# A change to a kernel

A Trainium2 kernel in raw Bass. Each change is traced through the code before it is run; then its result is given, and at the end why.

## The inputs

The reference program's inputs, by name, type and shape:

~~~text
x: float32 [8, 256, 512]
ctx_2048: float32 [8, 256, 512]
L0_attn_Wq: float32 [512, 2048]
L0_attn_Wk: float32 [512, 512]
L0_attn_Wv: float32 [512, 512]
L0_attn_Wo: float32 [2048, 512]
L0_attn_bo: float32 [512]
L0_xattn_ssm_kernel: float32 [32, 512]
L0_xattn_D: float32 [32]
L0_ffn_w_gate_up: float32 [4096, 512]
L0_ffn_w_proj: float32 [512, 2048]
~~~

## The kernel

This version passes the check below. Parts that the changes do not touch are left out, as marked.

~~~python
import itertools
from contextlib import ExitStack
import concourse.bass as bass
import numpy as np
from concourse import mybir
F32 = mybir.dt.float32
F16 = mybir.dt.float16
BF16 = mybir.dt.bfloat16
I32 = mybir.dt.int32
ALU = mybir.AluOpType
ACT = mybir.ActivationFunctionType
AX_X = mybir.AxisListType.X
# ... lines 13 to 15 left out
B, S, D = 8, 256, 512
# ... lines 17 to 23 left out
UNITS = K_UNITS + NG
LATE = 3
EARLY = UNITS - LATE
KEY_UNITS = {0: 0, 5: 1}
QUERY_UNITS = {n: g for g, n in enumerate(n for n in range(UNITS) if n not in KEY_UNITS)}
UNIT_OF_KEYS = {j: n for n, j in KEY_UNITS.items()}
UNIT_OF_QUERIES = {g: n for n, g in QUERY_UNITS.items()}
CB = NH * DH // P
CAUSAL = S + P
HM, HD = 32, 8
ND = HD // 2
NP = HD * ND + HD // 2
WRAP = HD + ND - 1
LB = D // P
HID = 4 * D
HB = HID // P
GROUP = 64
AHEAD = 4
WQT = (2 * HID * D + D * HID) // (P * 512) // B
GUT = 2 * HID // P // B
LN_EPS = 1e-5
RMS_EPS = float(np.finfo(np.float32).eps)
ACT_SCALE = 2.0 ** 8
W_TOP = 2.0 ** 13
QK_DOWN = 2.0 ** -16
V_DOWN = 2.0 ** -17
SQ = 32
Q_PIECES, O_PIECES = 4, 8
O_SHIFT = 2
RING = 3
# ... lines 54 to 59 stand in the diff
SLOPES = [float(np.float32(2.0) ** np.float32(-(h + 1) * 8.0 / NH)) for h in range(NH)]
def decoder_layer(nc, x, ctx_pairs, wq, wk, wv, wo, bo, kern, dcoef, w_gu, w_p, rope_cos, rope_sin, key_bias, query_bias,
                  ident, out):
    x2_d = nc.dram_tensor("x2_scratch", (B * S, D), F32).ap()
    halves_d = nc.dram_tensor("unit_halves", (UNITS, 4, HALF, REP, S), F16).ap()
    kpad_d = nc.dram_tensor("kernel_padded", (HM, P + D), F32).ap()
    guq_d = nc.dram_tensor("gate_up_ternary", (2 * HID, D), BF16).ap()
    pq_d = nc.dram_tensor("proj_ternary", (D, HID), BF16).ap()
    x_t = x.rearrange("b (i p) d -> b p i d", p=P)
    x2_t = x2_d.rearrange("(b i p) d -> b p i d", i=TT, p=P)
    out_t = out.rearrange("b (i p) d -> b p i d", p=P)
    gu_t = w_gu.rearrange("(b i p) d -> b p i d", i=GUT, p=P)
    p_t = w_p.rearrange("(r p) (b d) -> b p r d", p=P, b=B)
    guq_t = guq_d.rearrange("(b i p) d -> b p i d", i=GUT, p=P)
    pq_t = pq_d.rearrange("(r p) (b d) -> b p r d", p=P, b=B)
    with ExitStack() as stack:
        def sem(name):
            return stack.enter_context(nc.semaphore(name))
        def sb_in(where):
            return lambda name, shape, dt=F32: where.enter_context(nc.sbuf_tensor(name, shape, dt))
        sb = sb_in(stack)
        bank = stack.enter_context(nc.psum_tensor("bank", [P, 8, 512], F32))
        ident_s = sb("ident_s", [P, P])
        ln_stats = sb("ln_stats", [P, TT, 6])
        ln_mv = sb("ln_mv", [P, TT, 2])
        ln2_mv = sb("ln2_mv", [P, B * TT, 2])
        x2_mv = sb("x2_mv", [P, TT, 2])
        ln_var = sb("ln_var", [P, TT])
        ln_rstd = sb("ln_rstd", [P, TT])
        exponent = sb("exponent", [P, 1])
        with ExitStack() as p1:
# ... lines 91 to 115 left out
            wmax = sb1("wmax", [P, SCALES])
            wmax_piece = sb1("wmax_piece", [P, O_PIECES])
            wtop = sb1("wtop", [P, SCALES])
            wpow = sb1("wpow", [P, SCALES])
# ... lines 120 to 154 left out
                sqsum = sb3("sqsum", [P, 2, 2 * S])
                sumT = sb3("sumT", [P, S])
                mean = sb3("mean", [P, S // SQ])
                rms = sb3("rms", [P, S // SQ])
                rmsT = sb3("rmsT", [P, S])
                ones = sb3("ones", [P, P])
                square = toep[:, 0:2, :]
                tail_hi, tail_lo = [guT[:, k, :].bitcast(F16).rearrange("p (c s) -> p c s", c=HB) for k in range(2)]
                hn_lo = kv[:].rearrange("p a c n -> p (a c n)").bitcast(F16)[:, 0:HB * S].rearrange("p (c s) -> p c s", c=HB)
        wq_raw = region_o[:].rearrange("p (k n) -> p k n", k=DB)
        wo_parts = region_o[:].bitcast(F16).rearrange("p (c v r n) -> p c v r n", v=2, c=O_PIECES, n=D)
        wo_hi = [wo_parts[:, c, 0] for c in range(O_PIECES)]
        wo_lo = [wo_parts[:, c, 1] for c in range(O_PIECES)]
        wo_slots = region_o[:].rearrange("p (c r n) -> p c r n", c=O_PIECES, n=D)
        wo_raw = ([wo_slots[:, c + O_SHIFT] for c in range(O_PIECES - O_SHIFT)]
                  + [wffn[:, 2 * c + 2:2 * c + 4, :] for c in range(O_SHIFT)])
        wk_raw = region_c[:, 0:DB * KV].rearrange("p (k n) -> p k n", k=DB)
        wv_raw = region_c[:, DB * KV:2 * DB * KV].rearrange("p (k n) -> p k n", k=DB)
        sc = region_c[:].rearrange("p (n c) -> p n c", n=3)
        sc_first = sc[:, :, 0:REP * S].rearrange("p n (h s) -> p n h s", h=REP)
        sc_second = sc[:, :, REP * S:].rearrange("p n (h s) -> p n h s", h=REP)
        bias_rows = slice(2 * HALF, 2 * HALF + BIAS_ROWS)
        biased = slice(0, 2 * HALF + BIAS_ROWS)
        key_bias_s = xres[:, 0, 0:S // 2].bitcast(F16)
        kpad = ctx_lo[0:HM, CB // 2:].rearrange("p c s -> p (c s)").bitcast(F32)[:, 0:P + D]
        early_squares = ctx_hi[:, CB // 2:].rearrange("p c s -> p (c s)").bitcast(F32).rearrange("p (n c) -> p n c", c=P)
        wo_square, wo_ones = wffn[:, 0, 0:P], wffn[:, 0, P:2 * P]
        wffn_parts = wffn[:].rearrange("p t n -> p (t n)").bitcast(BF16).rearrange("p (v t n) -> p v t n", v=2, t=WQT)
        w_by, w_ternary = wffn_parts[:, 0], wffn_parts[:, 1]
        CUT_SLOT = 2
        w_cut = sc[:, CUT_SLOT].bitcast(BF16).rearrange("p (t n) -> p t n", t=WQT)
        I_K, I_V, I_O = 0, 3, 6
        I_Q = (1, 2, 4, 5)
        TOP_AT = ((7, 0), (7, 1), (7, 2), (7, 3), (7, 0), (7, 1), (1, 0))
        q_cols = [slice(c * (NH * DH // Q_PIECES), (c + 1) * (NH * DH // Q_PIECES)) for c in range(Q_PIECES)]
        o_rows = [slice(c * (CB // O_PIECES), (c + 1) * (CB // O_PIECES)) for c in range(O_PIECES)]
        k_cols, v_cols = slice(NH * DH, NH * DH + KV), slice(NH * DH + KV, NH * DH + 2 * KV)
        WEIGHTS = {
            I_K: (wk_raw, w_hi[:, :, k_cols], w_lo[:, :, k_cols]),
# ... lines 194 to 199 stand in the diff
        ident_in = sem("ident_in")
        rope_in = sem("rope_in")
        kern_in = sem("kern_in")
        w_in = [sem(f"w_in{n}") for n in range(2 + Q_PIECES)]
        wo_in = [sem(f"wo_in{n}") for n in range(O_PIECES)]
        xin_in = sem("xin_in")
        xres_in = sem("xres_in")
        wffn_in = sem("wffn_in")
# ... lines 208 to 213 stand in the diff
        w_lo_done = sem("w_lo_done")
        wo_hi_done = sem("wo_hi_done")
        wo_lo_done = sem("wo_lo_done")
        undo_done = sem("undo_done")
        kpad_step = sem("kpad_step")
        kpad_stored = sem("kpad_stored")
        fills = sem("fills")
        ln_step = sem("ln_step")
        var_done = sem("var_done")
        rstd_done = sem("rstd_done")
        ln_done = sem("ln_done")
        t_filled = sem("t_filled")
        hT_hi_done = sem("hT_hi_done")
        hT_lo_done = sem("hT_lo_done")
        v_filled = sem("v_filled")
        unit_filled = sem("unit_filled")
        unit_turned = sem("unit_turned")
        unit_summed = sem("unit_summed")
        unit_hi_done = sem("unit_hi_done")
        unit_lo_done = sem("unit_lo_done")
        unit_stored = [sem(f"unit_stored{n}") for n in range(2)]
        unit_in = [sem(f"unit_in{n}") for n in range(UNITS)]
        v_ready = sem("v_ready")
        bias_in = sem("bias_in")
        bias_done = sem("bias_done")
        sc_filled = sem("sc_filled")
        tanh_done = sem("tanh_done")
        exp_done = sem("exp_done")
        masked = sem("masked")
# ... lines 243 to 331 left out
        def _(sp):
# ... lines 333 to 348 left out
            def load_piece(n, dst, src):
                sp.dma_start(dst, src).then_inc(w_in[n], 16)
            sp.dma_start(ident_s[:], ident).then_inc(ident_in, 16)
            load_x(0)
            wq_t = wq.rearrange("(k p) n -> p k n", p=P)
            load_piece(I_K, wk_raw, wk.rearrange("(k p) n -> p k n", p=P))
            load_piece(I_Q[0], wq_raw[:, :, q_cols[0]], wq_t[:, :, q_cols[0]])
# ... lines 356 to 358 left out
            load_piece(I_Q[1], wq_raw[:, :, q_cols[1]], wq_t[:, :, q_cols[1]])
            load_piece(I_V, wv_raw, wv.rearrange("(k p) n -> p k n", p=P))
            for c in range(2, Q_PIECES):
                load_piece(I_Q[c], wq_raw[:, :, q_cols[c]], wq_t[:, :, q_cols[c]])
# ... lines 363 to 475 left out
        def _(pe):
# ... lines 477 to 483 left out
            def turn(b, i, to=0):
                pe.wait_ge(ln_done, TT * b + i + 1)
                for k in range(DB):
                    mm = pe.transpose(bank[:, to + i, k * P:(k + 1) * P], xin[:, i, k * P:(k + 1) * P], ident_s[:])
# ... lines 488 to 491 left out
            def project(b, n, first=False, to=None):
                if n == 0:
                    pe.wait_ge(hT_lo_done, TT * (b + 1))
                elif to is not None and n == 2:
                    pe.wait_ge(unit_turned, UNITS * b + 1)
                elif first and n in (6, 7):
                    pe.wait_ge(v_ready, n - 5)
                elif first and n >= 8:
                    pe.wait_ge(unit_turned, n - 1)
                elif not first and 3 <= n < EARLY:
                    pe.wait_ge(unit_turned, UNITS * b + n - 2)
                elif not first and n >= EARLY + TT:
                    pe.wait_ge(unit_turned, UNITS * b + n - 1)
                elif not first and n >= EARLY:
                    pe.wait_ge(v_ready, TT * b + n - EARLY + 1)
                col = NH * DH + 2 * P * KEY_UNITS[n] if n in KEY_UNITS else 2 * P * QUERY_UNITS[n]
                if to is None:
                    to = FIRST_BANKS[n] if first else unit_bank(n)
                for t in range(2):
                    mm = feature_tile(bank[:, to, t * S:(t + 1) * S], col + t * P)
                mm.then_inc(unit_filled, 1)
# ... lines 513 to 541 left out
            def values(b, g, first):
# ... lines 543 to 547 left out
                if g == 1 and first:
                    pe.wait_ge(wscale_step, SCALE_STEPS * I_Q[3] + 1)
# ... lines 550 to 570 left out
            def filler(b, step):
                if step < TT:
                    project_values(b, step, False)
                elif step < TT + LATE:
                    project(b, EARLY + step - TT)
                else:
                    output(b, step - WO_AFTER)
            def attend(b):
# ... lines 579 to 586 left out
                        for i in range(TT):
                            turn(b + 1, i)
                left = range(STEPS - WO_AFTER, NG)
                for n in range(EARLY):
                    project(b + 1, n)
                    if n < len(left):
                        output(b, left[n])
            def turn_x2(n):
                pe.wait_ge(h2_done, n + 1)
                if n >= len(X2_BANKS):
                    pe.wait_ge(qT_free, n - len(X2_BANKS) + 1)
                for k in range(LB):
                    mm = pe.transpose(bank[:, x2_bank(n), k * P:(k + 1) * P], hbuf[:, n % (2 * TT), k * P:(k + 1) * P], ident_s[:])
                mm.then_inc(t2_filled, 1)
            def last_batch():
                b = B - 1
                for step in range(STEPS):
                    filler(b, step)
                    if step < NG:
                        scores(b, step)
                    if step >= 2:
                        values(b, step - 2, False)
                    if step == NG:
                        pe.wait_ge(tanh_done, NG * B)
                    for n in X2_AT[step] if step in X2_AT else ():
                        turn_x2(n)
                for g in range(STEPS - WO_AFTER, NG):
                    output(b, g)
                    for n in X2_AT[STEPS + g]:
                        turn_x2(n)
# ... lines 617 to 623 stand in the diff
            def first_batch():
                pe.wait_ge(ident_in, 16)
                for i in range(TT):
                    turn(0, i)
                pe.wait_ge(fills, 3)
                top(I_K)
# ... lines 630 to 651 stand in the diff
                for step in range(2, STEPS):
                    if step == 3:
                        pe.wait_ge(w_lo_done, I_Q[3] + 1)
                    if 3 <= step < 5:
                        project(0, step + 5, True)
                    if step < NG:
                        scores(0, step, True)
                    values(0, step - 2, True)
                    if 6 <= step < 6 + len(AHEAD_BANKS):
                        project(1, step - 6, to=AHEAD_BANKS[step - 6])
                    if step == 5:
                        pe.wait_ge(unit_turned, UNITS)
                        for i in range(TT):
                            turn(1, i, WO_BANKS[0])
                    if step == NG:
                        pe.wait_ge(tanh_done, NG)
                        top(I_O)
                for n in range(len(AHEAD_BANKS), EARLY):
                    project(1, n)
                    if n == 3:
                        pe.wait_ge(unit_turned, UNITS + len(AHEAD_BANKS))
                    for g in range(2 * (n - 3), 2 * (n - 2)):
                        pe.wait_ge(wo_lo_done, g + 1)
                        output(0, g)
            first_batch()
            with pe.Fori(1, B - 1) as b:
                attend(b)
            last_batch()
            def convolve(h, n):
                p = n % 2
# ... lines 682 to 704 left out
            def turn_out(b, to=OUT):
                if to == OUT:
                    pe.wait_ge(staged, b + 1)
                for i in range(TT):
                    if to == FIRST_OUT:
                        pe.wait_ge((first_staged, staged)[i], 1)
                    for k in range(LB):
                        mm = pe.transpose(bank[:, to + i, k * P:(k + 1) * P], stage[:, k, i * P:(i + 1) * P], ident_s[:])
                    mm.then_inc(to_filled, 1)
            def turn_h3(b, to=OUT):
                for i in range(TT):
                    pe.wait_ge(h3_done, TT * b + i + 1)
                    for k in range(DB):
                        mm = pe.transpose(bank[:, to + i, k * P:(k + 1) * P], hbuf[:, i, k * P:(k + 1) * P], ident_s[:])
# ... lines 719 to 739 left out
            def down(b, last=False, tail=False):
                hi, lo, to = (tail_hi, tail_lo, 6) if tail else (hn_hi, hn_lo, 4)
                for c in range(HB):
# ... lines 743 to 748 left out
                    for i in range(TT) if not tail or c < TAIL_BOTH else ():
                        pe.matmul(bank[:, to + i, :], hi[:, c, i * P:(i + 1) * P], pT[:, c, :], start=(c == 0), stop=False)
# ... lines 751 to 754 left out
                for i in range(TT) if tail else ():
                    for c in range(TAIL_BOTH, HB):
                        pe.matmul(bank[:, to + i, :], hi[:, c, i * P:(i + 1) * P], pT[:, c, :], start=False, stop=False)
# ... lines 758 to 785 left out
        def _(act):
            def high(b, i, at=0):
                act.wait_ge(t_filled, TT * b + i + 1)
                act.activation(hT_hi[:, :, i * P:(i + 1) * P], bank[:, at + i, :].rearrange("p (k s) -> p k s", k=DB),
                               ACT.Copy, scale=ACT_SCALE).then_inc(hT_hi_done, 1)
            def take_values(b, i):
                act.wait_ge(v_filled, TT * b + i + 1)
                act.activation(v1[:, i, :, 0:DH], bank[:, WO_BANKS[i], :].rearrange("p (g c) -> p g c", g=NG),
                               ACT.Copy, scale=V_DOWN).then_inc(v_ready, 1)
            def high_weight(n):
                raw, hi, _ = WEIGHTS[n]
                act.wait_ge(wscale_step, SCALE_STEPS * (n + 1))
                act.activation(hi, raw, ACT.Copy, scale=wscale[:, n:n + 1]).then_inc(w_hi_done, 1)
            def high_wo(c):
                if c == 0:
                    act.wait_ge(wscale_step, SCALE_STEPS * (I_O + 1))
# ... lines 802 to 804 left out
                act.activation(wo_hi[c], wo_raw[c], ACT.Copy, scale=wscale[:, I_O:I_O + 1]).then_inc(wo_hi_done, 1)
# ... lines 806 to 812 left out
            def high_ctx(b, g, first):
# ... lines 814 to 816 left out
                act.activation(ctx_hi[:, 2 * g:2 * g + 2, :], ctx32[:, g % 2], ACT.Copy).then_inc(ctx_hi_done, 1)
            def high_unit(b, n, first=False):
                act.wait_ge(unit_summed, UNITS * b + n + 1)
                if n >= 2 or not first:
                    act.wait_ge(unit_stored[n % 2], 16 * (STORES * b + n // 2))
                act.copy(halves[:, n % 2, 0], parts[:, n % RING, 0]).then_inc(unit_hi_done, 1)
# ... lines 823 to 831 left out
            def soften(b, g):
                s = sc[:, g % 3]
                act.wait_ge(sc_filled, NG * b + g + 1)
                act.activation(s.rearrange("p (n c) -> p n c", n=3), bank[:, 0:3, :], ACT.Tanh,
                               scale=cap_scale[:, g // 2:g // 2 + 1]).then_inc(tanh_done, 1)
                act.wait_ge(tanh_done, NG * b + g + 1)
                act.activation(s, s, ACT.Exp, scale=CAP).then_inc(exp_done, 1)
            def attend(b):
                for step in range(STEPS):
# ... lines 841 to 853 left out
                    if 2 <= step < 2 + LATE:
                        high_unit(b, EARLY + step - 2)
# ... lines 856 to 858 left out
                for n in range(EARLY):
                    high_unit(b + 1, n)
# ... lines 861 to 867 left out
                heads = slice(n % TT * (HM // TT), (n % TT + 1) * (HM // TT))
                dst = qT[:, :, n // TT, heads, :]
                act.copy(dst[:, :, :, 0:HD], src)
                act.copy(dst[:, :, :, HD:WRAP], src[:, :, :, 0:WRAP - HD]).then_inc(qT_free, 1)
            def last_batch():
                b = B - 1
                for step in range(STEPS):
                    if step == CUT_SLOT:
                        act.wait_ge(quant_step, QUANT_STEPS * (b - 1) + DIGITS)
                    if step < NG:
                        soften(b, step)
                    if step < TT:
                        take_values(b, step)
                    if step >= 2:
                        take_sums(b, step - 2, False)
                    if step >= 3:
                        high_ctx(b, step - 3, False)
                    if 2 <= step < 2 + LATE:
                        high_unit(b, EARLY + step - 2)
                    if step == 5:
                        round_share(b)
                    if step == 7:
                        for part in range(2):
                            spread(b, gthr, w_by, THRESHOLDS, part)
                    for n in X2_AT[step] if step in X2_AT else ():
                        take_x2(n)
                high_ctx(b, NG - 1, False)
                for g in range(STEPS - WO_AFTER, NG):
                    for n in X2_AT[STEPS + g]:
# ... lines 897 to 912 stand in the diff
                act.wait_ge(fills, 3)
                take_values(0, 0)
                high_unit(0, 4, True)
                soften(0, 1)
                take_values(0, 1)
                high_unit(0, 5, True)
                high_weight(I_Q[3])
                high_unit(0, 6, True)
                for step in range(2, STEPS):
                    if step < NG:
                        soften(0, step)
                    take_sums(0, step - 2, True)
                    if step >= 3:
                        high_ctx(0, step - 3, True)
                    if step == 5:
                        for i in range(TT):
                            high(1, i, WO_BANKS[0])
                    if 7 <= step < 7 + len(AHEAD_BANKS):
                        high_unit(1, step - 7)
                    if step < 5:
                        high_unit(0, step + 5, True)
                    if step == 3:
                        round_share(0)
                    if step == NG + 1:
                        for c in range(O_SHIFT):
                            high_wo(c)
                high_ctx(0, NG - 1, True)
                high_wo(O_SHIFT)
                for n in range(len(AHEAD_BANKS), EARLY):
# ... lines 942 to 944 left out
                    high_unit(1, n)
# ... lines 946 to 968 left out
            def high3(b, p, at=OUT):
                for i in range(TT):
                    act.wait_ge(t3_filled, TT * b + i + 1)
                    act.activation(h3_hi[:, p, :, i * P:(i + 1) * P], bank[:, at + i, :].rearrange("p (k s) -> p k s", k=DB),
                                   ACT.Copy, scale=ACT_SCALE).then_inc(h3_hi_done, 1)
            def square_of(b, p, n, first):
# ... lines 975 to 977 left out
                act.activation(square[:, n % 2], hid[:, p, 2 * n:2 * n + 2, :].rearrange("p a s -> p (a s)"),
                               ACT.Square).then_inc(square_done, 1)
            def high_hidden(b, p, q, hi=hn_hi):
                act.wait_ge(hn_done, 4 * b + q + 1)
                act.copy(hi[:, 4 * q:4 * q + 4, :], hid[:, p, 4 * q:4 * q + 4, :]).then_inc(hn_hi_done, 1)
            def ffn(b, p, first=False, last=False):
# ... lines 984 to 986 left out
                for n in range(HB // 2):
                    act.wait_ge(up_filled, HB // 2 * b + n + 1)
                    act.activation(silu[:, n % 2], bank[:, n % 2, :], ACT.Silu, scale=1.0 / ACT_SCALE).then_inc(silu_done, 1)
# ... lines 990 to 1018 left out
        def _(dve):
# ... lines 1020 to 1023 left out
            def standardise(dst, src, i, n, done):
                dve.wait_ge(rstd_done, n + 1)
                dve.tensor_scalar(dst, src, ln_mv[:, i, 0:1], ln_rstd[:, i:i + 1], ALU.subtract, ALU.mult).then_inc(done, 1)
# ... lines 1027 to 1033 left out
            def low(b, i, at=0):
                dve.wait_ge(hT_hi_done, TT * b + i + 1)
                dve.scalar_tensor_tensor(hT_lo[:, :, i * P:(i + 1) * P], bank[:, at + i, :].rearrange("p (k s) -> p k s", k=DB),
                                         ACT_SCALE, hT_hi[:, :, i * P:(i + 1) * P], ALU.mult, ALU.subtract
                                         ).then_inc(hT_lo_done, 1)
            def rotate(b, n, first=False, to=None):
                if to is None:
                    to = FIRST_BANKS[n] if first else unit_bank(n)
                src = bank[:, to, :].rearrange("p (a s) -> p a s", a=2)
                slot = parts[:, n % RING]
                dve.wait_ge(unit_filled, UNITS * b + n + 1)
                if n >= RING or not first:
                    dve.wait_ge(unit_lo_done, UNITS * b + n - RING + 1 if n >= RING else UNITS * b)
                dve.tensor_tensor(slot[:, 0], src, cos_s[:].unsqueeze(1).to_broadcast([P, 2, S]), ALU.mult)
                dve.tensor_tensor(slot[:, 1], src[:, ::-1, :], sin_s[:], ALU.mult).then_inc(unit_turned, 1)
            def normalise(b, g, first):
                n = NG * b + g + 1
                if g or not first:
                    dve.wait_ge(pv_free, 2 * (NG * b + g))
                dve.wait_ge(sums_copied, n)
                dve.transpose(rsumT[:], rsum[:]).then_inc(rsum_turned, 1)
                dve.wait_ge(rsum_turned, n)
                dve.reciprocal(rinv[:], rsumT[:].rearrange("p (n c) -> p n c", c=SQ)[:, :, 0]).then_inc(rsum_inverted, 1)
                dve.wait_ge(rsum_inverted, n)
                dve.transpose(rsumT[:], rinv[:].unsqueeze(2).to_broadcast([P, 2 * S // SQ, SQ])).then_inc(rsum_done, 1)
                dve.wait_ge(rsum_done, n)
                if g >= 2:
                    dve.wait_ge(ctx_lo_done, NG * b + g - 1)
                elif g == 0 and not first:
                    dve.wait_ge(x2_ready, TT * b)
                for o in range(2):
                    rows = slice(o * DH, (o + 1) * DH)
                    dve.tensor_tensor(ctx32[rows, g % 2].rearrange("p h s -> p (h s)"), bank[0:DH, pv_bank(g, o), :],
                                      rsumT[rows], ALU.mult).then_inc(pv_free, 1)
            def output(b, i, dst=None):
                if i == 0:
                    dve.wait_ge(xres_in, 16 * (b + 1))
                dve.wait_ge(wo_filled, TT * b + i + 1)
                scratch = ctx32[:].rearrange("p a h s -> p (a h s)")[:, i * D:(i + 1) * D]
                dve.scalar_tensor_tensor(scratch, bank[:, WO_BANKS[i], :], undo_o[:], bo_s[:], ALU.mult, ALU.add
                                         ).then_inc(wo_undone, 1)
                dve.wait_ge(wo_undone, TT * b + i + 1)
                dve.tensor_tensor(xres[:, i, :] if dst is None else dst, xres[:, i, :], scratch, ALU.add).then_inc(x2_ready, 1)
            def largest(n):
                dve.wait_ge(w_in[n], 16)
# ... lines 1079 to 1085 stand in the diff
                where, part = TOP_AT[n]
                step = SCALE_STEPS * n
# ... lines 1088 to 1098 stand in the diff
                dve.tensor_scalar(wscale[:, one], winv[:, one], W_TOP, None, ALU.mult).then_inc(wscale_step, 1)
            def low_weight(n):
                raw, hi, lo = WEIGHTS[n]
                dve.wait_ge(w_hi_done, n + 1)
                dve.scalar_tensor_tensor(lo, raw, wscale[:, n:n + 1], hi, ALU.mult, ALU.subtract).then_inc(w_lo_done, 1)
            def lay_bias(c):
                by = 1.0 / (QK_DOWN * ACT_SCALE * W_TOP) ** 2
                q, one = slice(I_Q[c], I_Q[c] + 1), slice(c, c + 1)
                dve.wait_ge(wscale_step, SCALE_STEPS * (I_Q[c] + 1))
                dve.tensor_scalar(cap_scale[:, one], wpow[:, I_K:I_K + 1], wpow[:, q], by / (DH ** 0.5 * CAP),
                                  ALU.mult, ALU.mult).then_inc(undo_done, 1)
                dve.tensor_scalar(dist_scale[:, one], winv[:, I_K:I_K + 1], winv[:, q], 1.0 / (by * BIAS_SCALE),
                                  ALU.mult, ALU.mult).then_inc(undo_done, 1)
                if c == 0:
                    dve.wait_ge(consts_in, 16 * N_CONST)
                dve.wait_ge(undo_done, 2 * (c + 1))
                dve.tensor_scalar(k_low[bias_rows, 2 * c:2 * c + 2], key_bias_s[bias_rows].unsqueeze(1).to_broadcast([BIAS_ROWS, 2, S]),
                                  dist_scale[bias_rows, one], None, ALU.mult).then_inc(bias_done, 1)
            def largest_of_wo(c):
                dve.wait_ge(wo_in[c], 16)
                dve.tensor_reduce(wmax_piece[:, c:c + 1], wo_raw[c], AX_XY, ALU.max, apply_absolute_value=True
                                  ).then_inc(wpiece_done, 1)
                if c == O_PIECES - 1:
                    dve.wait_ge(wpiece_done, O_PIECES)
                    dve.tensor_reduce(wmax[:, I_O:I_O + 1], wmax_piece[:], AX_X, ALU.max).then_inc(wmax_done, 1)
                    square(I_O)
            def low_wo(c):
                dve.wait_ge(wo_hi_done, c + 1)
                dve.scalar_tensor_tensor(wo_lo[c], wo_raw[c], wscale[:, I_O:I_O + 1], wo_hi[c], ALU.mult, ALU.subtract
                                         ).then_inc(wo_lo_done, 1)
# ... lines 1129 to 1133 left out
            def find_thresholds(f):
# ... lines 1135 to 1139 left out
                dve.tensor_scalar(gscale[:], gsum[:], 1.0 / GROUP, 1e-8, ALU.mult, ALU.max).then_inc(quant_step, 1)
                dve.wait_ge(quant_step, base + 2)
                dve.tensor_scalar(gthr[:], gscale[:], 257.0 / 512.0, None, ALU.mult).then_inc(quant_step, 1)
                dve.wait_ge(quant_step, base + 3)
                cut = gthr[:].bitcast(I32)
                dve.tensor_scalar(cut, cut, -0x10000, None, ALU.bitwise_and).then_inc(quant_step, 1)
# ... lines 1146 to 1156 left out
            def scale_digits(f, part, direct=None):
                base = QUANT_STEPS * f + DIGITS
                dve.wait_ge(quant_step, base + part)
                if direct is not None:
                    digits = w_ternary.rearrange("p t (n c) -> p t n c", c=GROUP)
                    dve.tensor_tensor(digits, digits, direct, ALU.mult).then_inc(quant_step, 1)
                elif part == 0:
                    dve.wait_ge(spread_done, 4 * f + 4)
                    dve.tensor_tensor(w_ternary, w_ternary, w_by, ALU.mult).then_inc(quant_step, 1)
# ... lines 1166 to 1169 left out
            def low_unit(b, n):
                dve.wait_ge(unit_hi_done, UNITS * b + n + 1)
                dve.tensor_tensor(halves[:, n % 2, 1], parts[:, n % RING, 0], halves[:, n % 2, 0], ALU.subtract
                                  ).then_inc(unit_lo_done, 1)
            def attend(b):
                for step in range(STEPS):
                    if step == 0:
                        find_below(b - 1)
                    if 2 <= step < 2 + LATE:
                        rotate(b, EARLY + step - 2)
# ... lines 1180 to 1191 left out
                    if 2 <= step < 2 + LATE:
                        low_unit(b, EARLY + step - 2)
# ... lines 1194 to 1198 left out
                for n in range(EARLY):
                    rotate(b + 1, n)
                    if n:
                        low_unit(b + 1, n - 1)
# ... lines 1203 to 1206 left out
                low_unit(b + 1, EARLY - 1)
            def standardise_x2(n):
# ... lines 1209 to 1215 left out
                dve.tensor_scalar(hbuf[:, n % (2 * TT), :], x2r[:, n, :], ln2_mv[:, n, 0:1], ln2_rstd[:, n:n + 1],
                                  ALU.subtract, ALU.mult).then_inc(h2_done, 1)
            def last_batch():
                b = B - 1
                for step in range(STEPS):
# ... lines 1221 to 1225 left out
                    if 2 <= step < 2 + LATE:
                        rotate(b, EARLY + step - 2)
                    if step >= 2:
                        normalise(b, step - 2, False)
                    if 2 <= step < 2 + LATE:
                        low_unit(b, EARLY + step - 2)
                    if step == 2:
                        statistics_of_x2(b - 1, 2 * TT * b)
                    if step == 6:
                        find_thresholds(b)
                    if step == 7:
                        for n in range(4):
                            standardise_x2(n)
                    if step == NG:
                        for n in range(4, 6):
                            standardise_x2(n)
                        find_above(b, w_by)
                    if step == NG + 1:
                        for n in range(6, 10):
                            standardise_x2(n)
                find_below(b, w_by)
                for n in range(10, X2_EARLY):
                    standardise_x2(n)
                scale_digits(b, 0, gscale[:].unsqueeze(3).to_broadcast([P, WQT, 512 // GROUP, GROUP]))
                scale_digits(b, 1)
                for i in range(TT):
                    output(b, i, x2r[:, X2_EARLY + i, :])
                for i in range(TT):
                    dve.wait_ge(x2_ready, TT * b + i + 1)
                    n = X2_EARLY + i
                    statistics(x2r[:, n, :], i, (2 * B - 1) * TT + i, ln2_mv[:, n, :])
                for n in range(X2_EARLY, B * TT):
                    standardise_x2(n)
                scale_digits(b, 2)
            def first_batch():
                prepare(0, 0)
                dve.wait_ge(ident_in, 16)
# ... lines 1263 to 1302 stand in the diff
                rotate(0, 7, True)
                low_unit(0, 6)
                for step in range(2, STEPS):
                    if 3 <= step < 5:
                        rotate(0, step + 5, True)
                    if step == 4:
                        prepared(1)
                    normalise(0, step - 2, True)
                    if step == 5:
                        for i in range(TT):
                            low(1, i, WO_BANKS[0])
                    if step == 3:
                        prepare(1, TT)
                    if step < 5:
                        low_unit(0, step + 5)
                    if step < Q_PIECES:
                        lay_bias(step)
                    for c in {4: (0, 1), 5: (2, 3), 6: (4, 5), 7: (6, 7)}.get(step, ()):
                        largest_of_wo(c)
                    if 6 <= step < 6 + len(AHEAD_BANKS):
                        rotate(1, step - 6, to=AHEAD_BANKS[step - 6])
                    if 7 <= step < 7 + len(AHEAD_BANKS):
                        low_unit(1, step - 7)
                    if step == NG:
                        find_scale(I_O)
                        dve.wait_ge(wscale_step, SCALE_STEPS * I_O + 3)
                        dve.tensor_scalar(undo_o[:], wpow[:, I_V:I_V + 1], wpow[:, I_O:I_O + 1],
                                          1.0 / (ACT_SCALE * W_TOP * W_TOP * V_DOWN), ALU.mult, ALU.mult).then_inc(undo_done, 1)
                    if step == NG + 1:
# ... lines 1332 to 1334 left out
                for n in range(len(AHEAD_BANKS), EARLY):
                    rotate(1, n)
# ... lines 1337 to 1339 left out
                    if n > len(AHEAD_BANKS):
                        low_unit(1, n - 1)
# ... lines 1342 to 1347 left out
                low_unit(1, EARLY - 1)
# ... lines 1349 to 1365 left out
            def mix_behind(h, p, b):
# ... lines 1367 to 1370 left out
                dve.tensor_tensor(windows(slots, behind + 1, [[HD + 1, ND - 1], [1, HD]]), windows(y, HD, [[HD, ND - 1], [1, HD]]),
                                  same, ALU.mult)
                opposite = windows(y, ND * HD, [[1, ND]])
                dve.tensor_tensor(windows(slots, behind, [[HD + 1, ND]]), opposite, windows(q, ND, [[1, ND]]), ALU.mult)
                dve.tensor_tensor(windows(slots, HD * HD - ND, [[1, ND]]), opposite, windows(q, 0, [[1, ND]]), ALU.mult)
            def mix_ahead(h, p, b):
                y, q, slots = views(h, p, b)
                ahead = [[HD, ND], [1, HD]]
                return dve.tensor_tensor(windows(slots, 0, ahead), windows(y, 0, ahead), windows(q, 0, [[1, ND], [1, HD]]), ALU.mult)
# ... lines 1380 to 1405 left out
            def low3(b, p, at=OUT):
                for i in range(TT):
                    dve.wait_ge(h3_hi_done, TT * b + i + 1)
                    dve.scalar_tensor_tensor(h3_lo[:, p, :, i * P:(i + 1) * P], bank[:, at + i, :].rearrange("p (k s) -> p k s", k=DB),
                                             ACT_SCALE, h3_hi[:, p, :, i * P:(i + 1) * P], ALU.mult, ALU.subtract
                                             ).then_inc(h3_lo_done, 1)
            def gated(b, p, n):
                dve.wait_ge(silu_done, HB // 2 * b + n + 1)
                dve.scalar_tensor_tensor(hid[:, p, 2 * n:2 * n + 2, :].rearrange("p a s -> p (a s)"), bank[:, 2 + n % 2, :],
                                         1.0 / ACT_SCALE, silu[:, n % 2], ALU.mult, ALU.mult).then_inc(hid_done, 1)
            def mean_square(b, at=4):
# ... lines 1417 to 1419 left out
                dve.tensor_scalar(mean[:], sumT[:].rearrange("p (n c) -> p n c", c=SQ)[:, :, 0], 1.0 / (HID * ACT_SCALE ** 2),
                                  RMS_EPS / ACT_SCALE ** 2, ALU.mult, ALU.add).then_inc(mean_done, 1)
# ... lines 1422 to 1424 left out
            def scaled(b, p, q):
# ... lines 1426 to 1429 left out
                dve.tensor_tensor(h, h, rmsT[:].unsqueeze(1).to_broadcast([P, 4, S]), ALU.mult).then_inc(hn_done, 1)
            def low_hidden(b, p, q, hi=hn_hi, lo=hn_lo):
                dve.wait_ge(hn_hi_done, 4 * b + q + 1)
                rows = slice(4 * q, 4 * q + 4)
                dve.tensor_tensor(lo[:, rows, :], hid[:, p, rows, :], hi[:, rows, :], ALU.subtract).then_inc(hn_lo_done, 1)
            def finish(b, at=4):
                for i in range(TT):
                    tok = x2r[:, bass.ds(TT * b + i, 1), :].rearrange("p a d -> p (a d)")
                    dve.wait_ge(down_filled, TT * b + i + 1)
                    dve.scalar_tensor_tensor(tok, bank[:, at + i, :], 1.0 / ACT_SCALE, tok, ALU.mult, ALU.add).then_inc(y_done, 1)
# ... lines 1440 to 1462 left out
            one, others = slice(0, LB * B, B), slice(1, LB * B)
            mix_behind(HM - 1, 1, one)
            dve.wait_ge(mix_done, HM - 1)
            mix_ahead(HM - 1, 1, one).then_inc(first_mixed, 1)
            dve.wait_ge(first_mixed, 1)
            gather(HM - 1, 1, one, terms=HD)
            gather(HM - 2, 0, one).then_inc(first_mixed, 1)
# ... lines 1470 to 1494 left out
        def _(pool):
# ... lines 1496 to 1531 left out
            def products(n):
# ... lines 1533 to 1536 left out
                pool.tensor_tensor(kv[:, p, :, 0:ND * HD].rearrange("p c (n r) -> p c n r", r=HD), here, ahead, ALU.mult)
                pool.tensor_tensor(kv[:, p, :, ND * HD:NP], c[:, :, 0:ND], c[:, :, ND:HD], ALU.mult).then_inc(kv_ready, 1)
# ... lines 1539 to 1678 left out
~~~

## The check

Each version is built for the chip and then run in the instruction-level simulator with its race detector on. The run must end, and the outputs must be finite and agree with the reference within bounds. A version can fail by a data race, a semaphore race, a deadlock, NaN or inf, wrong values, a read of memory that it has not written, or a refusal by the build. The simulator fills memory that was never written with NaN and refuses most reads of bytes that still belong to an earlier tile.

## Change 1, to the kernel above

~~~diff
--- before.py
+++ after.py
@@ -54,6 +54,7 @@
 BIAS_SCALE = 2.0 ** 8
 BIAS_ROWS = 6
 W_FLOOR = 2.0 ** -3
+ROOT_BIAS = 2.0 ** 64
 SCALES = 2 + Q_PIECES + 1
 SCALE_STEPS = 5
 CAP = 30.0
@@ -194,6 +195,7 @@
             I_V: (wv_raw, w_hi[:, :, v_cols], w_lo[:, :, v_cols]),
             **{n: (wq_raw[:, :, c], w_hi[:, :, c], w_lo[:, :, c]) for n, c in zip(I_Q, q_cols)},
         }
+        BY_ROWS = range(I_K + 1, I_O)
         def square_and_ones(n):
             return (early_squares[:, n], early_squares[:, SCALES]) if n != I_O else (wo_square, wo_ones)
         consts_in = sem("consts_in")
@@ -208,6 +210,8 @@
         wpiece_done = sem("wpiece_done")
         wmax_done = sem("wmax_done")
         squared = sem("squared")
+        row_summed = sem("row_summed")
+        row_squared = sem("row_squared")
         top_filled = sem("top_filled")
         wscale_step = sem("wscale_step")
         w_hi_done = sem("w_hi_done")
@@ -617,7 +621,10 @@
             def top(n):
                 where, part = TOP_AT[n]
                 square, ones = square_and_ones(n)
-                pe.wait_ge(squared, n + 1)
+                if n in BY_ROWS:
+                    pe.wait_ge(row_squared, n)
+                else:
+                    pe.wait_ge(squared, 1 if n == I_K else 2)
                 if n == I_O:
                     pe.wait_ge(fills, 4)
                 pe.matmul(bank[:, where, part * P:(part + 1) * P], ones, square, start=True, stop=True).then_inc(top_filled, 1)
@@ -630,22 +637,22 @@
                 top(I_Q[0])
                 pe.wait_ge(w_lo_done, I_K + 1)
                 project(0, 0, True)
+                top(I_Q[1])
                 pe.wait_ge(w_lo_done, I_Q[0] + 1)
                 project(0, 1, True)
-                top(I_Q[1])
+                top(I_V)
                 project(0, 2, True)
+                top(I_Q[2])
                 pe.wait_ge(w_lo_done, I_Q[1] + 1)
-                project(0, 3, True)
-                top(I_V)
+                for n in range(3, 5):
+                    project(0, n, True)
+                top(I_Q[3])
                 scores(0, 0, True)
-                for n in range(4, 6):
-                    project(0, n, True)
-                top(I_Q[2])
+                project(0, 5, True)
                 pe.wait_ge(w_lo_done, I_V + 1)
                 project_values(0, 0, True)
                 scores(0, 1, True)
                 project_values(0, 1, True)
-                top(I_Q[3])
                 pe.wait_ge(w_lo_done, I_Q[2] + 1)
                 for n in range(6, 8):
                     project(0, n, True)
@@ -897,16 +904,28 @@
                         take_x2(n)
                 for n in range(X2_EARLY, B * TT):
                     take_x2(n)
+            def sum_rows(n):
+                raw, hi, _ = WEIGHTS[n]
+                act.wait_ge(w_in[n], 16)
+                act.activation(hi, raw, ACT.Square, accum_out=wmax[:, n:n + 1]).then_inc(row_summed, 1)
+                act.wait_ge(row_summed, n)
+                act.activation(square_and_ones(n)[0], ident_s[:], ACT.Copy, scale=wmax[:, n:n + 1]).then_inc(row_squared, 1)
             def first_batch():
-                high_weight(I_K)
+                act.wait_ge(ident_in, 16)
+                sum_rows(I_Q[0])
                 for i in range(TT):
                     high(0, i)
+                high_weight(I_K)
                 high_weight(I_Q[0])
-                for n in range(2):
-                    high_unit(0, n, True)
+                sum_rows(I_Q[1])
+                sum_rows(I_V)
                 high_weight(I_Q[1])
+                sum_rows(I_Q[2])
+                high_unit(0, 0, True)
+                sum_rows(I_Q[3])
+                high_unit(0, 1, True)
+                high_weight(I_V)
                 high_unit(0, 2, True)
-                high_weight(I_V)
                 soften(0, 0)
                 high_unit(0, 3, True)
                 high_weight(I_Q[2])
@@ -1079,7 +1098,7 @@
                 dve.tensor_reduce(wmax[:, n:n + 1], WEIGHTS[n][0], AX_XY, ALU.max, apply_absolute_value=True).then_inc(wmax_done, 1)
                 square(n)
             def square(n):
-                dve.wait_ge(wmax_done, n + 1)
+                dve.wait_ge(wmax_done, 1 if n == I_K else 2)
                 dve.tensor_scalar(square_and_ones(n)[0], ident_s[:], wmax[:, n:n + 1], None, ALU.mult).then_inc(squared, 1)
             def find_scale(n):
                 one = slice(n, n + 1)
@@ -1088,11 +1107,17 @@
                 dve.wait_ge(top_filled, n + 1)
                 dve.tensor_reduce(wtop[:, one], bank[:, where, part * P:(part + 1) * P], AX_X, ALU.max).then_inc(wscale_step, 1)
                 dve.wait_ge(wscale_step, step + 1)
-                dve.tensor_scalar(wpow[:, one].bitcast(I32), wtop[:, one].bitcast(I32), 0x7F800000, None,
-                                  ALU.bitwise_and).then_inc(wscale_step, 1)
-                dve.wait_ge(wscale_step, step + 2)
                 floor = 2.0 ** -50 if n in (I_V, I_O) else W_FLOOR
-                dve.tensor_scalar(wpow[:, one], wpow[:, one], floor, 2.0 ** 100, ALU.max, ALU.min).then_inc(wscale_step, 1)
+                if n in BY_ROWS:
+                    dve.tensor_scalar(wpow[:, one].bitcast(I32), wtop[:, one].bitcast(I32), 1, 0x7F800000,
+                                      ALU.logical_shift_right, ALU.bitwise_and).then_inc(wscale_step, 1)
+                    dve.wait_ge(wscale_step, step + 2)
+                    dve.tensor_scalar(wpow[:, one], wpow[:, one], ROOT_BIAS, floor, ALU.mult, ALU.max).then_inc(wscale_step, 1)
+                else:
+                    dve.tensor_scalar(wpow[:, one].bitcast(I32), wtop[:, one].bitcast(I32), 0x7F800000, None,
+                                      ALU.bitwise_and).then_inc(wscale_step, 1)
+                    dve.wait_ge(wscale_step, step + 2)
+                    dve.tensor_scalar(wpow[:, one], wpow[:, one], floor, 2.0 ** 100, ALU.max, ALU.min).then_inc(wscale_step, 1)
                 dve.wait_ge(wscale_step, step + 3)
                 dve.reciprocal(winv[:, one], wpow[:, one]).then_inc(wscale_step, 1)
                 dve.wait_ge(wscale_step, step + 4)
@@ -1263,40 +1288,35 @@
                 largest(I_K)
                 prepared(0)
                 find_scale(I_K)
-                largest(I_Q[0])
                 find_scale(I_Q[0])
                 low_weight(I_K)
                 for i in range(TT):
                     low(0, i)
                 low_weight(I_Q[0])
-                largest(I_Q[1])
+                find_scale(I_Q[1])
+                lay_bias(0)
                 dve.wait_ge(rope_in, 16 * N_ROPE)
                 rotate(0, 0, True)
+                low_weight(I_Q[1])
                 rotate(0, 1, True)
-                find_scale(I_Q[1])
-                lay_bias(0)
+                low_unit(0, 0)
+                find_scale(I_V)
                 rotate(0, 2, True)
-                low_unit(0, 0)
                 low_unit(0, 1)
-                low_weight(I_Q[1])
-                largest(I_V)
+                low_weight(I_V)
+                find_scale(I_Q[2])
+                rotate(0, 3, True)
                 low_unit(0, 2)
-                find_scale(I_V)
-                rotate(0, 3, True)
-                largest(I_Q[2])
-                low_weight(I_V)
                 rotate(0, 4, True)
+                lay_bias(1)
                 low_unit(0, 3)
-                find_scale(I_Q[2])
-                lay_bias(1)
+                low_weight(I_Q[2])
+                find_scale(I_Q[3])
+                rotate(0, 5, True)
+                low_unit(0, 4)
                 dve.memset(kpad[:, 0:P], 0.0).then_inc(kpad_step, 1)
                 dve.wait_ge(kern_in, 32)
                 dve.tensor_tensor(kpad[:, P:P + 1], kpad[:, P:P + 1], dcol[:], ALU.add).then_inc(kpad_step, 1)
-                largest(I_Q[3])
-                low_unit(0, 4)
-                rotate(0, 5, True)
-                low_weight(I_Q[2])
-                find_scale(I_Q[3])
                 low_unit(0, 5)
                 rotate(0, 6, True)
                 low_weight(I_Q[3])
~~~

### Trace

1. The hunks in order:
   - Constants: `ROOT_BIAS` = 2^64 and `BY_ROWS` = 1..5. With `I_Q = (1, 2, 4, 5)` and `I_V = 3`, that covers every weight but K (0) and O (6).
   - Semaphores: `row_summed` and `row_squared` are new.
   - `top`: it waits `row_squared >= n` for rows 1..5 and `squared >= 1` or `2` for K and O.
   - PE order: tops of Q1, V, Q2 and Q3 move earlier, among projects 0..5.
   - ACT: `sum_rows` is new. It writes `hi`, `wmax[:, n]` and the square slot. The first-batch order changes.
   - DVE `square`: `wmax_done` thresholds become 1 and 2.
   - DVE `find_scale`: a shift halves the exponent for rows 1..5.
   - DVE first batch: five `largest` calls go and the order changes.

2. Counts. `sum_rows` runs for 1, 2, 3, 4, 5, so `row_summed` and `row_squared` reach n at call n. `wmax_done` is raised by K and then O, giving 1 and 2, and `squared` does the same. Tops run 0, 1, 2, 3, 4, 5, 6, so `top_filled >= n + 1` names the right matmul. `find_scale` runs 0..5 in order, so `SCALE_STEPS * n` fits. `high_weight` and `low_weight` both run 0, 1, 2, 3, 4, 5. The counts agree.

3. Who writes the bytes read by `sum_rows`? `raw` is covered by `act.wait_ge(w_in[n], 16)`, and `ident_s` by the added `ident_in` wait. `wmax[:, n:n+1]` is written by `accum_out` and read as `scale` after `row_summed >= n`. The Trainium skill warns that an accumulator output used as the next scale is stale without a wait, and that wait is present. The discarded squares in `hi` are overwritten by `high_weight(n)`, which waits `wscale_step` 5(n+1). That value depends on `top(n)`, hence on `row_squared` n and `row_summed` n. `low_weight` loses its direct `w_in` wait, but `w_hi_done` carries the ACT wait to it.

4. Arithmetic. `ones` times the diagonal gives the row sums along the free axis, and the maximum is the largest row sum, 2^E·m. The biased exponent is 127+E. Shifting by one and masking leaves floor((127+E)/2), and times 2^64 the result is 2^floor((E+1)/2). E = -4 gives 2^-2; E = -3 gives 2^-1. An element is at most sqrt(sum), below 1.42 times that, so after `W_TOP` it stays below about 11600, inside fp16. A zero sum meets the floor, and 2^64 bounds the top, so the dropped `min` does not matter. The scale remains a power of two and is undone through the same `wpow` and `winv`. Values agree. The integer shift and mask on an int32 view are bit operations on DVE, and int32 is already the view in use.

5. Deadlock. DVE `find_scale(I_Q[1])` needs `top(I_Q[1])`, after `project(0, 0)`, which needs `w_lo_done` 1 and `hT_lo_done`; both are earlier on DVE. `find_scale(I_V)` needs `project(0, 1)`, with `w_lo_done` 2, also earlier. `low_unit(0, 0)` needs ACT past `high_weight(I_Q[1])` and `sum_rows(I_Q[2])`, whose inputs are earlier. `find_scale(I_Q[3])` needs projects 3 and 4, with `w_lo_done` 3. `rotate(0, 5)` follows `scores(0, 0)`, whose full waits are left out. `rotate(0, 6)` waits `unit_lo_done` 4, met after `low_unit(0, 3)`. No printed cycle appears.

6. Bank 7. `TOP_AT` puts K, Q0, Q1, V at (7, 0), (7, 1), (7, 2), (7, 3), then Q2 and Q3 at (7, 0) and (7, 1). Byte reuse first: Q2 overwrites part 0 read by `find_scale(I_K)`, and PE has passed `w_lo_done` 1. Q3 overwrites part 1 read by `find_scale(I_Q[0])`, and PE has passed `w_lo_done` 3. Bytes are safe.

7. Is the bank itself safe? The Trainium skill's PSUM page says a TensorE write and a VectorE read in one bank and quadrant collide even at disjoint columns, so guards must be by bank. Formerly `top(I_Q[0])` waited on `squared` 2, raised by DVE after `find_scale(I_K)` had read bank 7 and later steps had waited on that read. Now PE issues `top(I_K)` and then `top(I_Q[0])`, gated only by `row_squared >= 1`. ACT raises that after `ident_in`, `w_in[1]` and its own sum, with nothing from DVE in the chain. DVE meanwhile reads `bank[:, 7, 0:128]` on `top_filled >= 1`. PE's write to columns 128..255 of bank 7, all partitions, has no order against it.

8. The next tops. `top(I_Q[1])` follows PE's `w_lo_done` 1, which on DVE comes after `find_scale(I_Q[0])`; that one is ordered. `top(I_V)` has only `w_lo_done` 2 and `row_squared` 3. On ACT `sum_rows(I_V)` precedes `high_weight(I_Q[1])`, so `find_scale(I_Q[1])` may still be reading columns 256..383 while V writes 384..511. `top(I_Q[2])` waits `row_squared` 4, behind `high_weight(I_Q[1])` only. Nothing orders the part 3 read of `find_scale(I_V)` before it. `top(I_Q[3])` likewise has `w_lo_done` 3 and `row_squared` 5, and ACT reaches `high_weight(I_V)` only after `sum_rows(I_Q[3])`. The reads of V and Q2 are both open against it.

9. Projects 3 and 4. They wait `w_lo_done` 3, which formerly followed `rotate(0, 2)` and now follows only `rotate(0, 0)`. Whether `FIRST_BANKS` repeats a bank there is left out, so this stays undecided.

10. Weighing. Counts, scales, operands and waits for data close. The four tops of step 7 and step 8 write bank 7 with no edge from DVE's reads of the same bank. The old DVE squares supplied that edge as a side effect. The bytes are disjoint, so a pass is possible if the detector looks only at bytes, or if the check is by actual overlap and the timing separates them. The expected failure is a PSUM bank conflict, first between `top(I_Q[0])` and the reduce in `find_scale(I_K)`, or at the V and Q2 tops.

Verdict before the run: it fails with a data race (chance of passing: 36 in 100).

### Result

The version failed with a data race.

~~~text
PsumBankConflict: PSUM bank conflict (core 0): DVE READ(bank) and the earlier PE WRITE(bank) both use PSUM bank 7, partitions 0-31, and nothing orders them: the earlier instruction is PE instruction #10 and engine DVE is only synchronized with PE instructions through #9.
Prior Instruction I-579 :  PE Matmult wait:S[row_squared]>=1 out=[dt.float32@bank_set+3712:[[4096, 128], [1, 128]]] in=[dt.float32@ctx_hi_set+1152:[[2048, 128], [1, 128]], dt.float32@ctx_hi_set+1920:[[2048, 128], [1, 128]]] start_tensor_calc=True stop_tensor_calc=True tile_size=(128, 128) tile_position=(0, 0)  update:S[top_filled]++1
Current Instruction I-5802 : DVE TensorReduce wait:S[top_filled]>=1 out=[dt.float32@wtop_set:[[7, 128], [1, 1]]] in=[dt.float32@bank_set+3584:[[4096, 128], [1, 128]]] op=AluOpType.max axis=AxisListType.X  update:S[wscale_step]++1
~~~

## Trying a fix

Steps 7 and 8 found this. The earlier PE write at `bank_set+3712` is `top(I_Q[0])`, waiting only on `row_squared` 1; the current DVE read at 3584 is the reduce of `find_scale(I_K)`. Every row top needs the preceding reduce, which `wscale_step` `SCALE_STEPS * (n - 1) + 1` counts.

~~~diff
--- before.py
+++ after.py
@@ -624,4 +624,5 @@
                 if n in BY_ROWS:
                     pe.wait_ge(row_squared, n)
+                    pe.wait_ge(wscale_step, SCALE_STEPS * (n - 1) + 1)
                 else:
                     pe.wait_ge(squared, 1 if n == I_K else 2)
~~~

Tops 1 to 5 now wait for counts 1, 6, 11, 16 and 21, so bank 7 is written only after the preceding reduce. Each reduce needs only earlier PE work, and no printed wait closes a cycle. The waits also put `rotate(0, 1)` before project 3 and `rotate(0, 2)` before project 5. Projects 3 and 4 against `rotate(0, 2)` rest on the left-out `FIRST_BANKS`; that and other hidden waits are the remaining risk. Chance of passing: 77 in 100.

The patched version passed the check.

The run confirms that bank 7 has the order it lacked; the patched version was not run on a chip. The patch cures the fault. It orders the tops of Q0, V, Q2 and Q3 after the preceding reduce, which nothing ordered before. For `top(I_Q[1])` the new wait for 6 adds nothing, because `w_lo_done` 1 already follows that reduce. The run does not show which bank `FIRST_BANKS` gives projects 3 and 4, a line the try left open.

## Why change 1 failed

The deciding rule is in the Trainium skill's PSUM page: a TensorE write and a VectorE read of one bank and quadrant must not overlap in time, even at disjoint columns. Before the change, each row top waited for a square that DVE made after the preceding `find_scale`, so `squared` also ordered the bank.

On a chip such an overlap raises `PSUM_COLLISION` and mostly corrupts the read. Harm is possible whenever the two meet; not run.

The trace in hindsight. Steps 7 and 8 decided it, and step 7 named the reported pair. Recounted: `row_squared` reaches 1 to 5; `w_lo_done` 1 on DVE follows `find_scale(I_Q[0])`; E = -4 gives 2^-2; 1.4142 × 8192 is about 11585.

Step 8's tops of V, Q2 and Q3 lacked the same order against the preceding reduce. The message does not show them, and the patched version closes them with `wscale_step` 11, 16 and 21. Step 10's doubt about a detector that looks only at bytes is settled: it tests the bank.

Steps 5 and 9 rested on left-out lines. The patched version keeps projects 3 and 4 behind `w_lo_done` 3, and the wait for 16 in `top(I_Q[2])` adds `rotate(0, 1)` before them. The check accepts it, but the banks stay unprinted.

To carry over. When a producer of a matmul operand moves from the engine that reads the PSUM result to another engine, check whether the old wait also ordered the next write to that bank after the read. Compare banks and quadrants, not columns.
